# A change to a kernel

A Trainium2 kernel in raw Bass. Each change is traced through the code before it is run; then its result is given, and at the end why.

## The inputs

From the reference program:

~~~python
kernel_name = 'mk_flamingo_gated_d2_seqx_r8_1b5a06'
~~~

The reference program's inputs, by name, type and shape:

~~~text
x: float32 [8, 128, 512]
ctx_4096: float32 [8, 128, 512]
itok_BxS2_0_2047: int32 [8, 128]
g_xattn: float32 [2]
g_ffn: float32 [2]
L0_ffn_gate: float32 [8, 16]
L0_ffn_kernel: float32 [512, 512]
L0_ffn_bias: float32 [512]
L0_ffn_lora_A: float32 [16, 32, 512]
L0_ffn_lora_B: float32 [16, 512, 32]
L0_ffn_lora_A_shared: float32 [32, 512]
L0_ffn_lora_B_shared: float32 [512, 32]
L1_xattn_Wq: float32 [512, 512]
L1_xattn_Wk: float32 [512, 128]
L1_xattn_Wv: float32 [512, 128]
L1_xattn_Wo: float32 [512, 512]
L1_ffn_W_base: float32 [512, 512]
L1_ffn_b_base: float32 [512]
L1_ffn_W_gate: float32 [8, 512]
L1_ffn_W_thr: float32 [1, 512]
L1_ffn_b_thr: float32 [1]
L1_ffn_A: float32 [8, 16, 512]
L1_ffn_B: float32 [8, 512, 16]
~~~

## The kernel

This version passes the check below. Parts that the changes do not touch are left out, as marked.

~~~python
from contextlib import ExitStack
import concourse.bass as bass
import numpy as np
from concourse import mybir
ALU = mybir.AluOpType
ACT = mybir.ActivationFunctionType
AX = mybir.AxisListType
F32 = mybir.dt.float32
F32R = mybir.dt.float32r
I32 = mybir.dt.int32
P = 128
B = 8
D = 512
KC = D // P
SLOTS = 4
GROUPS = B // SLOTS
NL, R0 = 16, 32
H, G, DH = 32, 8, 16
REP = H // G
E, R1 = 8, 16
ER = E * R1
HGW = ER + E + 2
EPS = 1e-5
ROPE_THETA = 10000.0
BANKS = 8
class PsumRing:
    def __init__(self, setup, loop):
        self.place, self.before, self.count = {}, {}, [0] * BANKS
        last = self.assign(setup, False, [None] * BANKS)
        before = list(self.count)
        self.end_of_loop = self.assign(loop, True, last)
        self.per = [a - b for a, b in zip(self.count, before)]
# ... lines 33 to 48 left out
    def bank(self, name):
        return self.place[name][0]
    def nth(self, name, it):
        b, n, in_loop = self.place[name]
        return it * self.per[b] + n if in_loop else n
def setup_uses():
    u = [("GREP",)] + [("AEFF", c) for c in range(KC)] + [("LBT", c) for c in range(KC)]
    u += [("BEFF", h) for h in range(GROUPS)] + [("WBT", c) for c in range(KC)]
    u += [("AST",), ("BST",)] + [("AGT", c) for c in range(KC)] + [("MBT",)]
    return u
def loop_uses():
# ... lines 60 to 63 left out
          ("FFN0", 3), ("XT2", 1), ("Q", 0), ("KT", 0), ("Q", 1), ("QN", 0), ("XT2", 2)]
    for s in range(SLOTS + 1):
        if s:
            u.append(("MT", s - 1))
        if s == 1:
            u.append(("XT2", 3))
        if s >= 3:
            u.append(("XT3", s - 3))
        if s >= 2:
            u += [("UT", s - 2, 0), ("UT", s - 2, 1)]
        if s < SLOTS:
            u += [("QT", s, gp) for gp in range(G // 2)]
        if s >= 2:
            u.append(("CNT", s - 2))
        for g in range(G):
            if s:
                u.append(("S2", s - 1, g))
            if s < SLOTS:
                u.append(("S1", s, g))
            if s >= 2 and g == 1:
                u.append(("WO", s - 2))
            if s and g == 5:
                u.append(("PV", s - 1, 0))
        if s + 2 < SLOTS:
            u.append(("Q", s + 2))
        if s == 3:
            u += [("HG", 0), ("BASE", 0)]
        if s + 1 < SLOTS:
            u += [("KT", s + 1), ("QN", s + 1)]
        if s == SLOTS:
            u.append(("HG", 1))
        if s:
            u.append(("PV", s - 1, 1))
    u += [("BASE", 1), ("UT", 3, 0), ("UT", 3, 1), ("XT3", 2), ("CNT", 3), ("HG", 2), ("WO", 3),
          ("BASE", 2), ("HWT", 0), ("HWT", 1), ("XT3", 3), ("FREE", 0), ("FREE", 1), ("HG", 3), ("BASE", 3),
          ("HWT", 2), ("HWT", 3), ("FREE", 2), ("FREE", 3)]
    return u
HT_ORDER = ([("XT1", 0), ("XT1", 1), ("XT1", 2), ("XT1", 3), ("XT2", 0), ("XT2", 1), ("XT2", 2), ("XT2", 3)]
            + [("CNT", 0), ("XT3", 0), ("CNT", 1), ("XT3", 1), ("CNT", 2), ("XT3", 2), ("CNT", 3), ("XT3", 3)])
HT_SIDE = {("XT1", 0): 0, ("XT1", 1): 1, ("XT1", 2): 0, ("XT1", 3): 1, ("XT2", 0): 0, ("XT2", 1): 1, ("XT2", 2): 1,
           ("XT2", 3): 1, ("CNT", 0): 0, ("CNT", 1): 0, ("CNT", 2): 0, ("XT3", 0): 1, ("XT3", 1): 1, ("XT3", 2): 0,
           ("CNT", 3): 1, ("XT3", 3): 0}
XB3_ORDER = (1, 2, 0, 3)
GATE_STEPS = 11
def build(nc, x, ctx, pos, g_xattn, g_ffn, gate, w0, bias0, lora_a, lora_b, lora_as, lora_bs,
          wq, wk, wv, wo, w_base, b_base, w_gate, w_thr, b_thr, moe_a, moe_b, out):
    ring = PsumRing(setup_uses(), loop_uses())
    with ExitStack() as stack:
        def sb(name, shape, dt=F32):
            return stack.enter_context(nc.sbuf_tensor(name, [P] + shape, dt))
        def sem(name):
            return stack.enter_context(nc.semaphore(name))
        stack.enter_context(nc.allow_non_contiguous_dma(reason="small tables and LoRA factors"))
        ident = sb("ident", [P])
        mask_r = sb("mask_r", [R0])
# ... lines 119 to 121 left out
        gate_rep = sb("gate_rep", [KC, B])
        tg = sb("tg", [4])
        bthr = sb("bthr", [1])
        half_neg = sb("half_neg", [1])
# ... lines 126 to 135 left out
        w0_s = sb("w0_s", [2, KC, D], F32R)
# ... lines 137 to 147 left out
        X = sb("X", [SLOTS, D])
        XB = sb("XB", [SLOTS, D])
        C = sb("C", [SLOTS, D])
        V1 = sb("V1", [SLOTS, G, 32])
        KO = sb("KO", [SLOTS, G * DH])
        XN = sb("XN", [2, D])
        HT = sb("HT", [2, KC, 2, P], F32R)
        KT1 = sb("KT1", [2, 2, G * DH])
        KS = sb("KS", [G // 2, 2, 2, 32])
        QN = sb("QN", [2, REP * P], F32R)
        sel_q = sb("sel_q", [G // 2, 6, 32], F32R)
        PR = sb("PR", [SLOTS, P])
        QT = sb("QT", [2, G // 2, REP * P], F32R)
        KBD = sb("KBD", [2, G // 2, 2, P], F32R)
        NM = sb("NM", [REP, G])
        NMHL = sb("NMHL", [REP, 2 * G])
        MT = sb("MT", [REP * P], F32R)
        PT = sb("PT", [G, REP * P])
        CU = sb("CU", [2, REP * P])
        RS = sb("RS", [2, REP, REP])
        AXT = sb("AXT", [2, 2, P], F32R)
        HWT = sb("HWT", [2, 2, P], F32R)
# ... lines 170 to 180 left out
        QO = XB[:, 1]
# ... lines 182 to 192 left out
        psum = [stack.enter_context(nc.psum_tensor(f"bank{n}", [P, 512], F32)) for n in range(BANKS)]
        filled = [sem(f"filled{n}") for n in range(BANKS)]
        pos_in, gate_in, bias_in, lora_a_in, lora_b_in, w_kv_in, w0_in, wq_in, w_base_in, wo_in, small_in, bs_in = (
            sem(n) for n in ("pos_in", "gate_in", "bias_in", "lora_a_in", "lora_b_in", "w_kv_in", "w0_in", "wq_in",
                             "w_base_in", "wo_in", "small_in", "bs_in"))
# ... lines 198 to 209 left out
        ln_stats, ln_var, ln_eps, ln_rstd, xn_ready, resid_done = (
            sem(n) for n in ("ln_stats", "ln_var", "ln_eps", "ln_rstd", "xn_ready", "resid_done"))
# ... lines 212 to 225 left out
        def filled_at(name, it=0):
            return filled[ring.bank(name)], ring.nth(name, it) + 1
        def drained(name, it=0):
# ... lines 229 to 264 left out
        def pair_n(p, it):
            return it * (SLOTS // 2) + (p + 1)
        def ln_n(layer, s, it):
            return it * 4 * SLOTS + (layer * SLOTS + s + 1)
        def ht_n(name, it):
            return it * len(HT_ORDER) + (HT_ORDER.index(name) + 1)
        def xb3_n(s, it):
            return it * SLOTS + (XB3_ORDER.index(s) + 1)
        def slot_n(s, it):
            return it * SLOTS + (s + 1)
        block = stack.enter_context(nc.Block())
        @block.sync
        def _(sp):
# ... lines 278 to 280 left out
            for c in range(KC):
                sp.dma_start(lora_b_nat_v[:, c], lora_b_v[:, c]).then_inc(lora_b_in, 16)
            sp.dma_start(CU[:], w0_v[:, 0:2]).then_inc(w0_in, 16)
            sp.dma_start(XN[:], w0_v[:, 2:4]).then_inc(w0_in, 16)
            sp.dma_start(wo_raw, wo.rearrange("(c p) n -> p c n", p=P)).then_inc(wo_in, 16)
            sp.dma_start(wkv[:, :, 0:P], wk.rearrange("(c p) n -> p c n", p=P)).then_inc(w_kv_in, 16)
# ... lines 287 to 307 left out
            def store_group(it):
                for s in range(SLOTS):
                    sp.wait_ge(resid_done, ln_n(3, s, it))
                    sp.dma_start(out[it * SLOTS + s], XB[:, s]).then_inc(out_stored[s], 16)
# ... lines 312 to 324 left out
        def _(pool):
# ... lines 326 to 346 left out
            pool.tensor_tensor(gsel, mask_r[:].unsqueeze(1).unsqueeze(1).to_broadcast([P, KC, B, R0]),
                               gate_rep[:].unsqueeze(3).to_broadcast([P, KC, B, R0]), ALU.mult).then_inc(gsel_made, 1)
            pool.wait_ge(gates_done, 1)
            pool.wait_ge(bias_in, 32)
            for layer in range(2):
# ... lines 352 to 357 left out
            def ln_scale(layer, s, it):
                pool.wait_ge(ln_var, ln_n(layer, s, it))
                pool.tensor_tensor(ve[:, s % 2], mv[:, s % 2, 1:2], eps_t[:], ALU.add).then_inc(ln_eps, 1)
                pool.wait_ge(ln_eps, ln_n(layer, s, it))
                pool.tensor_tensor(rstd[:, s % 2], ve[:, s % 2], half_neg[:], ALU.pow).then_inc(ln_rstd, 1)
            def add_bias(layer, s, it):
                if layer == 0:
                    pool.wait_ge(resid_done, ln_n(0, s, it))
                    pool.wait_ge(out_stored[s], 16 * (it + 1))
                else:
                    pool.wait_ge(resid_done, ln_n(2, s, it))
                pool.tensor_tensor(XB[:, s], X[:, s], gbias[:, layer], ALU.add).then_inc(
                    xb3_ready if layer else xb_ready, 1)
            def rotate(dst, a, b, done):
                pool.tensor_tensor(dst[0], a[0], b[1], ALU.add).then_inc(done, 1)
                pool.tensor_tensor(dst[1], a[1], b[0], ALU.add).then_inc(done, 1)
            def k_add(s, it):
                pool.wait_ge(k_prod, 2 * slot_n(s, it))
                a, b = (KT1[:, s % 2, j].rearrange("p (g h d) -> p h g d", g=G, h=2) for j in range(2))
                o = KO[:, s].rearrange("p (g h d) -> p h g d", g=G, h=2)
                rotate([o[:, 0], o[:, 1]], [a[:, 0], a[:, 1]], [b[:, 0], b[:, 1]], ko_ready)
            def k_lo(s, it):
                pool.wait_ge(ks_hi, slot_n(s, it))
                pool.tensor_tensor(KS[:, :, :, 1], KO[:, s].rearrange("p (g n) -> p g n", n=32).unsqueeze(2)
                                   .to_broadcast([P, G // 2, 2, 32]), KS[:, :, :, 0], ALU.subtract).then_inc(ks_lo, 1)
            def q_add(s, it):
                pool.wait_ge(q_prod, 2 * slot_n(s, it))
                if s:
                    pool.wait_ge(*filled_at(("QN", s - 1), it))
                a, b = (qr[:, j].rearrange("p (g r h d) -> p h g r d", g=G, r=REP, h=2) for j in range(2))
                o = QO.rearrange("p (r g h d) -> p h g r d", g=G, r=REP, h=2)
                rotate([o[:, 0], o[:, 1]], [a[:, 0], a[:, 1]], [b[:, 0], b[:, 1]], qo_ready)
            with pool.Fori(0, GROUPS, 1) as it:
# ... lines 391 to 419 left out
                add_bias(1, 2, it)
                pool.wait_ge(*filled_at(("CNT", SLOTS - 1), it))
                add_bias(1, 0, it)
                ln_scale(3, 3, it)
                add_bias(1, 3, it)
        @block.scalar
        def _(act):
# ... lines 427 to 430 left out
            act.dma_start(wq_raw, wq.rearrange("(c p) n -> p c n", p=P)).then_inc(wq_in, 16)
            act.dma_start(tg[:, 0:2], g_xattn.unsqueeze(0).to_broadcast([P, 2])).then_inc(gates_in, 16)
            act.dma_start(tg[:, 2:4], g_ffn.unsqueeze(0).to_broadcast([P, 2])).then_inc(gates_in, 16)
            act.dma_start(bthr[:], b_thr.unsqueeze(0).to_broadcast([P, 1])).then_inc(gates_in, 16)
            act.dma_start(gbias[:, 0], bias0.unsqueeze(0).to_broadcast([P, D])).then_inc(bias_in, 16)
            act.dma_start(gbias[:, 1], b_base.unsqueeze(0).to_broadcast([P, D])).then_inc(bias_in, 16)
            act.dma_start(bs_nat, lora_bs.rearrange("(c p) r -> p c r", p=P)).then_inc(bs_in, 16)
            def copy(out_ap, in_ap):
                return act.activation(out_ap, in_ap, ACT.Copy)
            act.wait_ge(rope_args, 2)
            act.activation(rope_sin[:, :, 0], ang[:], ACT.Sin).then_inc(trig_done, 1)
            act.activation(rope_cos[:], turns[:], ACT.Sin).then_inc(trig_done, 1)
            act.wait_ge(gates_in, 48)
            act.activation(tg[:], tg[:], ACT.Tanh).then_inc(gates_done, 1)
            act.wait_ge(w0_in, 32)
            copy(w0_s[:, 0, 0:2], CU[:]).then_inc(w0_hi, 1)
            copy(w0_s[:, 0, 2:4], XN[:]).then_inc(w0_hi, 1)
            for c in range(KC):
                act.wait_ge(*filled_at(("AEFF", c)))
                copy(a_eff[:, c], psum[ring.bank(("AEFF", c))][:, 0:B * R0].rearrange("p (b r) -> p b r", b=B)
                     ).then_inc(aeff_done, 1)
            act.wait_ge(wq_in, 16)
            copy(wq_s[:, 0], wq_raw).then_inc(wq_hi, 1)
            act.wait_ge(wo_in, 16)
            copy(wo_s[:, 0], wo_raw).then_inc(wo_hi, 1)
            for c in range(KC):
                act.wait_ge(*filled_at(("WBT", c)))
                copy(wb_s[:, 0, c], psum[ring.bank(("WBT", c))][:]).then_inc(wb_hi, 1)
            act.wait_ge(*filled_at(("AST",)))
            shared_a = psum[ring.bank(("AST",))][:, 0:KC * R0].rearrange("p (c r) -> p c r", c=KC).unsqueeze(2)
            copy(a_cat[:, 0, :, 1::2], shared_a.to_broadcast([P, KC, 2, R0])).then_inc(ast_hi, 1)
            for c in range(KC):
                act.wait_ge(*filled_at(("AGT", c)))
                copy(ag_s[:, 0, c], psum[ring.bank(("AGT", c))][:, 0:HGW]).then_inc(agt_hi, 1)
            act.wait_ge(*filled_at(("MBT",)))
            copy(mb_s[:, 0], psum[ring.bank(("MBT",))][:]).then_inc(mbt_hi, 1)
            def hi_of_transposed(name, it):
                act.wait_ge(*filled_at(name, it))
                copy(HT[:, 0, :, HT_SIDE[name]], psum[ring.bank(name)][:].rearrange("p (c t) -> p c t", c=KC)
                     ).then_inc(ht_hi, 1)
            def exp0(s, it):
                act.wait_ge(max0_ready, slot_n(s, it))
                act.activation(PR[:, s], psum[ring.bank(("SIM", s))][:, 0:P], ACT.Exp, bias=smx[:, s, 0:1],
                               accum_out=smx[:, s, 1:2]).then_inc(exp0_done, 1)
            def xt0_copy(s, it):
                act.wait_ge(*filled_at(("XT0", s), it))
                act.activation(xt0[:, s % 2], psum[ring.bank(("XT0", s))][:].rearrange("p (c t) -> p c t", c=KC),
                               ACT.Copy, scale=P ** -0.5).then_inc(xt0_ready, 1)
            def a_cat_hi(p, it):
                if p:
                    act.wait_ge(*filled_at(("AX", p - 1), it))
                copy(a_cat[:, 0, :, 0::2], a_eff[:, :, bass.ds(it * SLOTS + 2 * p, 2)]).then_inc(acat_hi, 1)
            def b_cat_hi(p, it):
                act.wait_ge(braw_ready, 2 * pair_n(p, it))
                copy(b_cat[:, 0], b_raw[:]).then_inc(bcat_hi, 1)
            def keys_hi(s, it):
                act.wait_ge(ko_ready, 2 * slot_n(s, it))
                if s:
                    act.wait_ge(*filled_at(("KT", s - 1), it))
                copy(KS[:, :, :, 0].bitcast(F32R), KO[:, s].rearrange("p (g n) -> p g n", n=32).unsqueeze(2)
                     .to_broadcast([P, G // 2, 2, 32])).then_inc(ks_hi, 1)
            def value_heads(s, it):
                act.wait_ge(k_prod, 2 * slot_n(s, it))
                copy(V1[:, s, :, 0:DH], psum[ring.bank(("KV", s))][:, P:2 * P].rearrange("p (g d) -> p g d", g=G)
                     ).then_inc(v_ready, 1)
            def axt_hi_part(p, it):
                act.wait_ge(*filled_at(("AX", p), it))
                copy(AXT[:, 0], psum[ring.bank(("AX", p))][:, 0:2 * P].rearrange("p (s t) -> p s t", s=2)
                     ).then_inc(axt_hi, 1)
            def key_blocks(s, it):
                act.wait_ge(*filled_at(("KT", s), it))
                for g2 in range(2):
                    act.activation(KBD[:, s % 2, :, g2], psum[ring.bank(("KT", s))][:].rearrange(
                        "p (g t) -> p g t", g=G // 2), ACT.Copy, scale=mask_g[:, g2:g2 + 1]).then_inc(kbd_ready, 1)
            def queries_hi(s, it):
                act.wait_ge(*filled_at(("QN", s), it))
                copy(QN[:, 0], psum[ring.bank(("QN", s))][:]).then_inc(qn_hi, 1)
            def experts_to_sbuf(s, it):
                act.wait_ge(*filled_at(("HG", s), it))
                copy(hgs[s // 2][:, s % 2], psum[ring.bank(("HG", s))][:, 0:HGW]).then_inc(hg_ready, 1)
            def gate_exponentials(p, it):
                act.wait_ge(gate_args, 2 * pair_n(p, it))
                act.activation(gt[:, 2 * p:2 * p + 2], gt[:, 2 * p:2 * p + 2], ACT.Exp).then_inc(gate_exp, 1)
            def hi_of_experts(s, it):
                act.wait_ge(*filled_at(("HWT", s), it))
                copy(HWT[:, s % 2, 0], psum[ring.bank(("HWT", s))][:, 0:P]).then_inc(hwt_hi, 1)
            with act.Fori(0, GROUPS, 1) as it:
                a_cat_hi(0, it)
                for s in range(SLOTS):
                    act.wait_ge(*filled_at(("CT", s), it))
                    copy(ct[:, s], psum[ring.bank(("CT", s))][:].rearrange("p (c t) -> p c t", c=KC)).then_inc(
                        ct_ready, 1)
                xt0_copy(0, it)
# ... lines 524 to 532 left out
                keys_hi(0, it)
                hi_of_transposed(("XT1", 0), it)
                hi_of_transposed(("XT1", 1), it)
                value_heads(1, it)
                axt_hi_part(0, it)
                value_heads(2, it)
                a_cat_hi(1, it)
                hi_of_transposed(("XT1", 2), it)
                hi_of_transposed(("XT1", 3), it)
                b_cat_hi(1, it)
                axt_hi_part(1, it)
                value_heads(3, it)
                hi_of_transposed(("XT2", 0), it)
                hi_of_transposed(("XT2", 1), it)
                key_blocks(0, it)
                queries_hi(0, it)
                hi_of_transposed(("XT2", 2), it)
                for s in range(SLOTS + 1):
                    if s:
                        act.wait_ge(*filled_at(("MT", s - 1), it))
                        copy(MT[0:2 * G], psum[ring.bank(("MT", s - 1))][0:2 * G]).then_inc(mt_ready, 1)
                    if s == 1:
                        hi_of_transposed(("XT2", 3), it)
                    if s >= 3:
                        hi_of_transposed(("XT3", s - 3), it)
                    if s < SLOTS:
                        for gp in range(G // 2):
                            act.wait_ge(*filled_at(("QT", s, gp), it))
                            copy(QT[:, s % 2, gp], psum[ring.bank(("QT", s, gp))][:]).then_inc(qt_done, 1)
                    if s >= 2:
                        hi_of_transposed(("CNT", s - 2), it)
                    if s:
                        for g in range(G):
                            act.wait_ge(*filled_at(("S2", s - 1, g), it))
                            act.activation(PT[:, g], psum[ring.bank(("S2", s - 1, g))][:], ACT.Exp).then_inc(
                                exp1_done, 1)
                            if g == 3 and s + 1 < SLOTS:
                                keys_hi(s + 1, it)
                    if s == 0:
                        keys_hi(1, it)
                    if s:
                        act.wait_ge(*filled_at(("PV", s - 1, 0), it))
                        copy(CU[:, 0], psum[ring.bank(("PV", s - 1, 0))][:]).then_inc(cu_by_act, 1)
                    if s == 3:
                        experts_to_sbuf(0, it)
                    if s + 1 < SLOTS:
                        queries_hi(s + 1, it)
                        key_blocks(s + 1, it)
                experts_to_sbuf(1, it)
                hi_of_transposed(("XT3", 2), it)
                hi_of_transposed(("CNT", 3), it)
                gate_exponentials(0, it)
                experts_to_sbuf(2, it)
                hi_of_experts(0, it)
                hi_of_experts(1, it)
                hi_of_transposed(("XT3", 3), it)
                experts_to_sbuf(3, it)
                gate_exponentials(1, it)
                hi_of_experts(2, it)
                hi_of_experts(3, it)
        @block.vector
        def _(dve):
            def recip(out_ap, in_ap):
                return dve.reciprocal(out_ap, in_ap)
            round_up = 1.5 * 2.0 ** 23
            c1, c2 = 6.28125, float(np.float32(2 * np.pi - 6.28125))
            c3 = float(np.float32(2 * np.pi - 6.28125 - c2))
            below_pi = 3.1415925
            step = [0]
            def rope(ins):
                step[0] += 1
                ins.then_inc(rope_step, 1)
                dve.wait_ge(rope_step, step[0])
# ... lines 606 to 634 left out
            def minus_hi(lo_ap, whole, hi_ap):
                return dve.tensor_tensor(lo_ap, whole, hi_ap.bitcast(F32), ALU.subtract)
            for c in range(KC):
                dve.wait_ge(*filled_at(("LBT", c)))
                dve.tensor_copy(lora_b_t[:, c], psum[ring.bank(("LBT", c))][:]).then_inc(lbt_done, 1)
            dve.wait_ge(w0_hi, 2)
            minus_hi(w0_s[:, 1, 0:2], CU[:], w0_s[:, 0, 0:2]).then_inc(w0_lo, 1)
            minus_hi(w0_s[:, 1, 2:4], XN[:], w0_s[:, 0, 2:4]).then_inc(w0_lo, 1)
            dve.wait_ge(wq_hi, 1)
            minus_hi(wq_s[:, 1], wq_raw, wq_s[:, 0]).then_inc(wq_lo, 1)
# ... lines 645 to 664 left out
            minus_hi(mb_s[:, 1], psum[ring.bank(("MBT",))][:], mb_s[:, 0]).then_inc(mbt_lo, 1)
            dve.wait_ge(gates_done, 1)
            dve.wait_ge(trig_done, 2)
            dve.wait_ge(sin_signed, 1)
            dve.wait_ge(beff_done, GROUPS)
            dve.wait_ge(braw_shared, 2)
            def ln_moments(layer, s, it):
                if layer == 0:
                    dve.wait_ge(x_in[s], 16 * (it + 1))
                else:
                    dve.wait_ge(resid_done, ln_n(layer - 1, s, it))
                dve.bn_stats(stats[:, s % 2], X[:, s]).then_inc(ln_stats, 1)
                dve.wait_ge(ln_stats, ln_n(layer, s, it))
                dve.memset(wait_spot[:], 0.0)
                dve.bn_aggr(mv[:, s % 2], stats[:, s % 2]).then_inc(ln_var, 1)
            def ln_normalize(layer, s, it):
                dve.wait_ge(ln_rstd, ln_n(layer, s, it))
                if s >= 2:
                    dve.wait_ge(*filled_at((f"XT{layer}", s - 2), it))
                elif layer:
                    dve.wait_ge(*filled_at((f"XT{layer - 1}", s + 2), it))
                dve.tensor_scalar(XN[:, s % 2], X[:, s], mv[:, s % 2, 0:1], rstd[:, s % 2], ALU.subtract,
                                  ALU.mult).then_inc(xn_ready, 1)
            def lo_of_transposed(name, it):
                dve.wait_ge(ht_hi, ht_n(name, it))
                side = HT_SIDE[name]
                minus_hi(HT[:, 1, :, side], psum[ring.bank(name)][:].rearrange("p (c t) -> p c t", c=KC),
                         HT[:, 0, :, side]).then_inc(ht_lo, 1)
            def residual(layer, s, it):
                name = (("CTX0", "FFN0", "WO", "BASE")[layer], s)
                dve.wait_ge(*filled_at(name, it))
                y = psum[ring.bank(name)][:]
                if layer == 0:
                    dve.tensor_tensor(X[:, s], y, X[:, s], ALU.add).then_inc(resid_done, 1)
                elif layer == 2:
                    dve.scalar_tensor_tensor(out=X[:, s], in0=y, scalar=tg[:, 1:2], in1=X[:, s], op0=ALU.mult,
                                             op1=ALU.add).then_inc(resid_done, 1)
                elif layer == 1:
                    dve.wait_ge(xb_ready, slot_n(s, it))
                    dve.scalar_tensor_tensor(out=X[:, s], in0=y, scalar=tg[:, 2:3], in1=XB[:, s], op0=ALU.mult,
                                             op1=ALU.add).then_inc(resid_done, 1)
                else:
                    dve.wait_ge(xb3_ready, xb3_n(s, it))
                    dve.scalar_tensor_tensor(out=XB[:, s], in0=y, scalar=tg[:, 3:4], in1=XB[:, s], op0=ALU.mult,
                                             op1=ALU.add).then_inc(resid_done, 1)
            def max0(s, it):
                dve.wait_ge(*filled_at(("SIM", s), it))
                dve.tensor_reduce(smx[:, s, 0:1], psum[ring.bank(("SIM", s))][:, 0:P], AX.X, ALU.max,
                                  negate=True).then_inc(max0_ready, 1)
            def probabilities0(s, it):
                dve.wait_ge(exp0_done, slot_n(s, it))
                recip(smx[:, s, 2:3], smx[:, s, 1:2]).then_inc(sum0_inv, 1)
                dve.wait_ge(sum0_inv, slot_n(s, it))
                dve.tensor_scalar(PR[:, s], PR[:, s], smx[:, s, 2:3], tg[:, 0:1], ALU.mult, ALU.mult).then_inc(
                    p0_ready, 1)
            def a_cat_lo(p, it):
                dve.wait_ge(acat_hi, pair_n(p, it))
                minus_hi(a_cat[:, 1, :, 0::2], a_eff[:, :, bass.ds(it * SLOTS + 2 * p, 2)],
                         a_cat[:, 0, :, 0::2]).then_inc(acat_lo, 1)
            def b_raw_rows(p, it):
                if p:
                    dve.wait_ge(*filled_at(("FFN0", 2 * p - 1), it))
                for j in range(2):
                    r = R0 * (2 * p + j)
                    dve.tensor_copy(b_raw[64 * j:64 * j + R0], b_eff[r:r + R0, bass.ds(it, 1)].squeeze(1)
                                    ).then_inc(braw_ready, 1)
            def b_cat_lo(p, it):
                dve.wait_ge(bcat_hi, pair_n(p, it))
                minus_hi(b_cat[:, 1], b_raw[:], b_cat[:, 0]).then_inc(bcat_lo, 1)
            def axt_lo_part(p, it):
                dve.wait_ge(axt_hi, pair_n(p, it))
                minus_hi(AXT[:, 1], psum[ring.bank(("AX", p))][:, 0:2 * P].rearrange("p (s t) -> p s t", s=2),
                         AXT[:, 0]).then_inc(axt_lo, 1)
# ... lines 738 to 745 left out
            def k_products(s, it):
                dve.wait_ge(*filled_at(("KV", s), it))
                if s >= 2:
                    dve.wait_ge(ko_ready, 2 * slot_n(s - 2, it))
                rotate_products(psum[ring.bank(("KV", s))][:, 0:G * DH], KT1[:, s % 2, 0], KT1[:, s % 2, 1], G, s,
                                it, k_prod)
            def q_products(s, it):
                dve.wait_ge(*filled_at(("Q", s), it))
                if s:
                    dve.wait_ge(qo_ready, 2 * slot_n(s - 1, it))
                rotate_products(psum[ring.bank(("Q", s))][:], qr[:, 0], qr[:, 1], H, s, it, q_prod)
            def queries_lo(s, it):
                dve.wait_ge(qn_hi, slot_n(s, it))
                minus_hi(QN[:, 1], psum[ring.bank(("QN", s))][:], QN[:, 0]).then_inc(qn_lo, 1)
            def negative_max(s, it):
                dve.wait_ge(max1_done, it * G * SLOTS + G * (s + 1))
                dve.tensor_copy(NMHL[:, :, 0:G].bitcast(F32R), NM[:]).then_inc(nm_hi, 1)
                dve.wait_ge(nm_hi, slot_n(s, it))
                dve.tensor_tensor(NMHL[:, :, G:2 * G], NM[:], NMHL[:, :, 0:G], ALU.subtract).then_inc(nm_lo, 1)
            def attention_rows(s, half, it):
                name = ("UT", s, half)
                n = it * 2 * SLOTS + (2 * s + half + 1)
                dve.wait_ge(*filled_at(name, it))
                u = psum[ring.bank(name)][:].rearrange("p (r j w) -> p r j w", r=REP, j=REP)
                recip(RS[:, half], u[:, :, :, DH]).then_inc(rs_ready, 1)
                dve.wait_ge(rs_ready, n)
                o = cn[:, half * (D // 2):(half + 1) * (D // 2)].rearrange("p (j r d) -> p r j d", j=REP, r=REP)
                dve.tensor_tensor(o, u[:, :, :, 0:DH], RS[:, half].unsqueeze(3).to_broadcast([P, REP, REP, DH]),
                                  ALU.mult).then_inc(cn_ready, 1)
            with dve.Fori(0, GROUPS, 1) as it:
# ... lines 776 to 785 left out
                max0(1, it)
                probabilities0(0, it)
                max0(2, it)
                probabilities0(1, it)
                a_cat_lo(0, it)
                b_raw_rows(0, it)
                max0(3, it)
                probabilities0(2, it)
                probabilities0(3, it)
                for s in range(2):
                    residual(0, s, it)
                    ln_moments(1, s, it)
                b_cat_lo(0, it)
                ln_normalize(1, 0, it)
                residual(0, 2, it)
                ln_normalize(1, 1, it)
                residual(0, 3, it)
                ln_moments(1, 2, it)
                lo_of_transposed(("XT1", 0), it)
                lo_of_transposed(("XT1", 1), it)
                ln_moments(1, 3, it)
                k_products(1, it)
                ln_normalize(1, 2, it)
                axt_lo_part(0, it)
                ln_normalize(1, 3, it)
                k_products(2, it)
                a_cat_lo(1, it)
                residual(1, 0, it)
                ln_moments(2, 0, it)
                lo_of_transposed(("XT1", 2), it)
                b_raw_rows(1, it)
                lo_of_transposed(("XT1", 3), it)
                residual(1, 1, it)
                ln_moments(2, 1, it)
                b_cat_lo(1, it)
                k_products(3, it)
                axt_lo_part(1, it)
                ln_normalize(2, 0, it)
                ln_normalize(2, 1, it)
                residual(1, 2, it)
                ln_moments(2, 2, it)
                lo_of_transposed(("XT2", 0), it)
                residual(1, 3, it)
                ln_moments(2, 3, it)
                lo_of_transposed(("XT2", 1), it)
# ... lines 831 to 836 left out
                for s in range(SLOTS + 1):
# ... lines 838 to 865 left out
                    if s:
                        dve.wait_ge(*filled_at(("PV", s - 1, 1), it))
                        dve.tensor_copy(CU[:, 1], psum[ring.bank(("PV", s - 1, 1))][:]).then_inc(cu_by_dve, 1)
                    if s + 2 < SLOTS:
                        q_products(s + 2, it)
                count = [0]
                def gate_op(ins):
                    count[0] += 1
                    ins.then_inc(gate_step, 1)
                    dve.wait_ge(gate_step, it * (SLOTS // 2 * GATE_STEPS) + count[0])
                def expert_gates(p):
                    both = slice(2 * p, 2 * p + 2)
                    gates, d, t = hgs[p][:, :, ER:ER + E], gd[:, both], gt[:, both]
                    w, w_norm = gw[:, 0, both], gw[:, 1, both]
                    dve.wait_ge(hg_ready, slot_n(2 * p + 1, it))
                    gate_op(dve.tensor_reduce(d[:, :, 0], gates, AX.X, ALU.max))
                    dve.tensor_tensor(t[:, :, 0:E], gates, d[:, :, 0:1].to_broadcast([P, 2, E]),
                                      ALU.subtract).then_inc(gate_args, 1)
                    dve.tensor_scalar(t[:, :, E], hgs[p][:, :, ER + E], bthr[:], -1.0, ALU.add, ALU.mult).then_inc(
                        gate_args, 1)
                    dve.wait_ge(gate_exp, pair_n(p, it))
                    dve.tensor_scalar(d[:, :, 2], t[:, :, E], 1.0, None, ALU.add).then_inc(one_plus, 1)
                    gate_op(dve.tensor_reduce(d[:, :, 1], t[:, :, 0:E], AX.X, ALU.add))
                    dve.wait_ge(one_plus, pair_n(p, it))
                    gate_op(recip(d[:, :, 3:5], d[:, :, 1:3]))
                    gate_op(dve.tensor_tensor(w, t[:, :, 0:E], d[:, :, 3:4].to_broadcast([P, 2, E]), ALU.mult))
                    gate_op(dve.scalar_tensor_tensor(out=w, in0=d[:, :, 4:5].to_broadcast([P, 2, E]),
                                                     scalar=-1.0 / 8.0, in1=w, op0=ALU.mult, op1=ALU.add))
                    gate_op(dve.tensor_scalar(w, w, 0.0, None, ALU.max))
                    gate_op(dve.tensor_reduce(d[:, :, 5], w, AX.X, ALU.add))
                    gate_op(dve.tensor_scalar(d[:, :, 6], d[:, :, 5], 0.0, None, ALU.is_equal))
                    gate_op(dve.tensor_tensor(d[:, :, 7], d[:, :, 5], d[:, :, 6], ALU.add))
                    gate_op(recip(d[:, :, 8], d[:, :, 7]))
                    gate_op(dve.scalar_tensor_tensor(out=w_norm, in0=w, scalar=32.0 / 16.0,
                                                     in1=d[:, :, 8:9].to_broadcast([P, 2, E]), op0=ALU.mult,
                                                     op1=ALU.mult))
                    assert count[0] == (p + 1) * GATE_STEPS
                    for j in range(2):
                        h = hgs[p][:, j, 0:ER].rearrange("p (e r) -> p e r", e=E)
                        dve.tensor_tensor(h, h, w_norm[:, j].unsqueeze(2).to_broadcast([P, E, R1]),
                                          ALU.mult).then_inc(hw_ready, 1)
                def lo_of_experts(s):
                    dve.wait_ge(hwt_hi, slot_n(s, it))
                    minus_hi(HWT[:, s % 2, 1], psum[ring.bank(("HWT", s))][:, 0:P], HWT[:, s % 2, 0]).then_inc(
                        hwt_lo, 1)
                attention_rows(3, 0, it)
                attention_rows(3, 1, it)
                lo_of_transposed(("XT3", 2), it)
                lo_of_transposed(("CNT", 3), it)
                expert_gates(0)
                residual(2, 3, it)
                ln_moments(3, 3, it)
                lo_of_experts(0)
                lo_of_experts(1)
                ln_normalize(3, 3, it)
                lo_of_transposed(("XT3", 3), it)
                residual(3, 0, it)
                residual(3, 1, it)
                expert_gates(1)
                lo_of_experts(2)
                lo_of_experts(3)
                residual(3, 2, it)
                residual(3, 3, it)
        @block.tensor
        def _(pe):
            def wait_each(waits, it):
                first, now = waits(0), waits(it)
                for n, (signal, value) in enumerate(first):
                    others = [(v, m) for m, (sg, v) in enumerate(first) if sg is signal and m != n]
                    if all((value, n) > other for other in others):
                        pe.wait_ge(*now[n])
            def take(name, it=0, data=lambda it: []):
                before = ring.before[name]
                wait_each(lambda it: ([drained(before, it)] if before is not None else []) + data(it), it)
                return psum[ring.bank(name)]
            def transposes(name, pieces, it=0, data=lambda it: []):
                bank, col = take(name, it, data), 0
                for n, piece in enumerate(pieces):
                    k, m = piece.shape[0], piece.shape[1]
                    last = pe.transpose(bank[0:m, col:col + k], piece, ident[0:k, 0:k])
                    col += k
                last.then_inc(filled[ring.bank(name)], 1)
            def split_products(bank_ap, x_hl, w_hl, chunks, first=True, last=True):
                n = 0
                for c in range(chunks):
                    for i, j in ((0, 0), (1, 0), (0, 1)):
                        mm = pe.matmul(bank_ap, x_hl(i, c), w_hl(j, c), start=(first and n == 0),
                                       stop=(last and n == 3 * chunks - 1))
                        n += 1
                return mm
# ... lines 956 to 995 left out
            def contexts(s, it):
                pe.wait_ge(ctx_in[s], 16 * (it + 1))
                transposes(("CT", s), [C[:, s, c * P:(c + 1) * P] for c in range(KC)], it)
            def normalized(layer, s, it):
                pe.wait_ge(xn_ready, ln_n(layer, s, it))
                transposes((f"XT{layer}", s), [XN[:, s % 2, c * P:(c + 1) * P] for c in range(KC)], it)
            def scores0(s, it):
                bank = take(("SIM", s), it, lambda it: [(ct_ready, slot_n(s, it)), (xt0_ready, slot_n(s, it))])
                for c in range(KC):
                    mm = pe.matmul(bank[:, 0:P], xt0[:, s % 2, c], ct[:, s, c], start=(c == 0), stop=(c == KC - 1))
                mm.then_inc(filled[ring.bank(("SIM", s))], 1)
            def context0(s, it):
                pe.wait_ge(p0_ready, slot_n(s, it))
                pe.matmul(take(("CTX0", s), it)[:], PR[:, s], C[:, s], start=True, stop=True).then_inc(
                    filled[ring.bank(("CTX0", s))], 1)
            def keys_values(s, it):
                bank = take(("KV", s), it, lambda it: [(ct_ready, slot_n(s, it))])
                for c in range(KC):
                    mm = pe.matmul(bank[:, 0:2 * P], ct[:, s, c], wkv[:, c], start=(c == 0), stop=(c == KC - 1))
                mm.then_inc(filled[ring.bank(("KV", s))], 1)
            def lora_down(p, it):
                pe.wait_ge(acat_lo, pair_n(p, it))
                pe.wait_ge(ht_lo, ht_n(("XT1", 2 * p + 1), it))
                bank = take(("AX", p), it)
                split_products(bank[:, 0:2 * P], lambda i, c: a_cat[:, i, c].rearrange("p b r -> p (b r)"),
                               lambda j, c: HT[:, j, c].rearrange("p s t -> p (s t)"), KC).then_inc(
                    filled[ring.bank(("AX", p))], 1)
# ... lines 1023 to 1030 left out
            def queries(s, it):
                side = HT_SIDE[("XT2", s)]
                pe.wait_ge(wq_lo, 1)
                bank = take(("Q", s), it, lambda it: [(ht_lo, ht_n(("XT2", s), it))])
                split_products(bank[:], lambda i, c: HT[:, i, c, side], lambda j, c: wq_s[:, j, c], KC).then_inc(
                    filled[ring.bank(("Q", s))], 1)
            def keys_on_rows(s, it):
                pe.wait_ge(ks_lo, slot_n(s, it))
                transposes(("KT", s), [KS[:, gp].rearrange("p a b n -> p (a b n)") for gp in range(G // 2)], it)
            def queries_to_rows(s, it):
                pe.wait_ge(qo_ready, 2 * slot_n(s, it))
                transposes(("QN", s), [QO[:, r * P:(r + 1) * P] for r in range(REP)], it)
            def queries_on_rows(s, gp, it):
                bank = take(("QT", s, gp), it, lambda it: [(qn_lo, slot_n(s, it))])
                sel = sel_q[:, gp].rearrange("p b n -> p (b n)")
                pe.matmul(bank[:], sel[:, 0:P], QN[:, 0], start=True, stop=False)
                pe.matmul(bank[:], sel[:, 64:64 + P], QN[:, 1], start=False, stop=True).then_inc(
                    filled[ring.bank(("QT", s, gp))], 1)
            def scores_for_max(s, g, it):
                gp, m = g // 2, g % 2
                bank = take(("S1", s, g), it, lambda it: [(kbd_ready, 2 * slot_n(s, it)), drained(("QT", s, gp), it)])
                for r in range(2):
                    col = (2 * m + r) * P
                    mm = pe.matmul(bank[:, r * 2 * P:(r + 1) * 2 * P], QT[:, s % 2, gp, col:col + P],
                                   KBD[:, s % 2, gp].rearrange("p g t -> p (g t)"), start=(r == 0), stop=(r == 1),
                                   skip_group_check=True)
                mm.then_inc(filled[ring.bank(("S1", s, g))], 1)
            def max_on_rows(s, it):
                pe.wait_ge(nm_lo, slot_n(s, it))
                bank = take(("MT", s), it)
                for r in range(REP):
                    mm = pe.transpose(bank[0:2 * G, r * P:(r + 1) * P], NMHL[:, r], ident[:])
                mm.then_inc(filled[ring.bank(("MT", s))], 1)
            def scores_less_max(s, g, it):
                bank = take(("S2", s, g), it, lambda it: [(mt_ready, slot_n(s, it))])
                pe.matmul(bank[:], KBD[:, s % 2, g // 2, g % 2], QT[:, s % 2, g // 2], start=True, stop=False)
                pe.matmul(bank[:], pick_g[:, g:g + 1].to_broadcast([P, P]), MT[:], start=False, stop=True).then_inc(
                    filled[ring.bank(("S2", s, g))], 1)
            def values(s, half, it):
                bank = take(("PV", s, half), it, lambda it: [
                    (v_ready, slot_n(s, it)), (exp1_done, it * G * SLOTS + (G * s + 4 * (half + 1)))])
                for j in range(4):
                    g = 4 * half + j
                    mm = pe.matmul(bank[32 * j:32 * j + 32], V1[:, s, g], PT[:, g], start=True, stop=True)
                mm.then_inc(filled[ring.bank(("PV", s, half))], 1)
            def values_to_tokens(s, half, it):
                transposes(("UT", s, half), [CU[:, half, r * P:(r + 1) * P] for r in range(REP)], it,
                           lambda it: [(cu_by_dve if half else cu_by_act, slot_n(s, it))])
            def outputs_on_rows(s, it):
                pe.wait_ge(cn_ready, 2 * slot_n(s, it))
                transposes(("CNT", s), [cn[:, c * P:(c + 1) * P] for c in range(KC)], it)
            def attention_out(s, it):
                bank = take(("WO", s), it, lambda it: [(ht_lo, ht_n(("CNT", s), it))])
                side = HT_SIDE[("CNT", s)]
                pe.wait_ge(wo_lo, 1)
                split_products(bank[:], lambda i, c: HT[:, i, c, side], lambda j, c: wo_s[:, j, c], KC).then_inc(
                    filled[ring.bank(("WO", s))], 1)
            def experts_down(s, it):
                side = HT_SIDE[("XT3", s)]
                pe.wait_ge(agt_lo, KC)
                bank = take(("HG", s), it, lambda it: [(ht_lo, ht_n(("XT3", s), it))])
                split_products(bank[:, 0:HGW], lambda i, c: HT[:, i, c, side], lambda j, c: ag_s[:, j, c],
                               KC).then_inc(filled[ring.bank(("HG", s))], 1)
            def base(s, it):
                side = HT_SIDE[("XT3", s)]
                pe.wait_ge(wb_lo, KC)
                split_products(take(("BASE", s), it)[:], lambda i, c: HT[:, i, c, side], lambda j, c: wb_s[:, j, c],
                               KC, last=False)
            def experts_on_rows(s, it):
                pe.wait_ge(hw_ready, slot_n(s, it))
                transposes(("HWT", s), [hgs[s // 2][:, s % 2, 0:ER]], it)
            def experts_up(s, it):
                pe.wait_ge(mbt_lo, 1)
                pe.wait_ge(hwt_lo, slot_n(s, it))
                split_products(psum[ring.bank(("BASE", s))][:], lambda i, c: HWT[:, s % 2, i], lambda j, c: mb_s[:, j],
                               1, first=False).then_inc(filled[ring.bank(("BASE", s))], 1)
            with pe.Fori(0, GROUPS, 1) as it:
                for s in range(SLOTS):
# ... lines 1109 to 1127 left out
                ffn0(0, it)
                normalized(1, 2, it)
                ffn0(1, it)
                normalized(1, 3, it)
                keys_values(3, it)
                lora_down(1, it)
                ffn0(2, it)
                normalized(2, 0, it)
                ffn0(3, it)
                normalized(2, 1, it)
                queries(0, it)
                keys_on_rows(0, it)
                queries(1, it)
                queries_to_rows(0, it)
                normalized(2, 2, it)
                for s in range(SLOTS + 1):
                    if s:
                        max_on_rows(s - 1, it)
                    if s == 1:
                        normalized(2, 3, it)
                    if s >= 3:
                        normalized(3, s - 3, it)
                    if s >= 2:
                        values_to_tokens(s - 2, 0, it)
                        values_to_tokens(s - 2, 1, it)
                    if s < SLOTS:
                        for gp in range(G // 2):
                            queries_on_rows(s, gp, it)
                    if s >= 2:
                        outputs_on_rows(s - 2, it)
                    for g in range(G):
                        if s:
                            scores_less_max(s - 1, g, it)
                        if s < SLOTS:
                            scores_for_max(s, g, it)
                        if s >= 2 and g == 1:
                            attention_out(s - 2, it)
                        if s and g == 5:
                            values(s - 1, 0, it)
                    if s + 2 < SLOTS:
                        queries(s + 2, it)
                    if s == 3:
                        experts_down(0, it)
                        base(0, it)
                    if s + 1 < SLOTS:
                        keys_on_rows(s + 1, it)
                        queries_to_rows(s + 1, it)
                    if s == SLOTS:
                        experts_down(1, it)
                    if s:
                        values(s - 1, 1, it)
                base(1, it)
                values_to_tokens(3, 0, it)
                values_to_tokens(3, 1, it)
                normalized(3, 2, it)
                outputs_on_rows(3, it)
                experts_down(2, it)
                attention_out(3, it)
                base(2, it)
                experts_on_rows(0, it)
                experts_on_rows(1, it)
                normalized(3, 3, it)
                experts_up(0, it)
                experts_up(1, it)
                experts_down(3, it)
                base(3, it)
                experts_on_rows(2, it)
                experts_on_rows(3, it)
                experts_up(2, it)
                experts_up(3, it)
                wait_each(lambda it: [drained(name, it) for name in ring.end_of_loop], it)
_INS = ["x", "ctx_4096", "itok_BxS2_0_2047", "g_xattn", "g_ffn", "L0_ffn_gate", "L0_ffn_kernel", "L0_ffn_bias",
        "L0_ffn_lora_A", "L0_ffn_lora_B", "L0_ffn_lora_A_shared", "L0_ffn_lora_B_shared", "L1_xattn_Wq",
        "L1_xattn_Wk", "L1_xattn_Wv", "L1_xattn_Wo", "L1_ffn_W_base", "L1_ffn_b_base", "L1_ffn_W_gate",
        "L1_ffn_W_thr", "L1_ffn_b_thr", "L1_ffn_A", "L1_ffn_B"]
def kernel(**inputs):
# ... lines 1204 to 1207 left out
    for name in _INS:
        a = np.ascontiguousarray(inputs[name])
        arrays[f"in_{name}"] = a
        args.append(nc.dram_tensor(f"in_{name}", a.shape, mybir.dt.from_np(a.dtype), kind="ExternalInput").ap())
    args.append(nc.dram_tensor("out_0", (B, P, D), F32, kind="ExternalOutput").ap())
# ... lines 1213 to 1216 left out
~~~

## The check

Each version is built for the chip and then run in the instruction-level simulator with its race detector on. The run must end, and the outputs must be finite and agree with the reference within bounds. A version can fail by a data race, a semaphore race, a deadlock, NaN or inf, wrong values, a read of memory that it has not written, or a refusal by the build. The simulator fills memory that was never written with NaN and refuses most reads of bytes that still belong to an earlier tile. The race detector takes semaphore waits and drains, with what follows from them, as order. Queue order serves between TensorE's matmuls and transposes, except in the row-tile case below; on another engine it does not order a compute instruction's write after an earlier compute instruction's read, whatever the distance. It also counts as data races, when nothing orders them, two engines on one PSUM bank and 32-partition quadrant, reads included; two matmuls from different row tiles of one tiling mode into one bank and quadrant; and two Pool instructions in which different Q7 cores both read or both write the same 16 partitions, the cores being counted from each operand's start partition. A wait on an engine's compute instruction covers its earlier compute instructions. Most reads of SBUF or PSUM bytes last written under another tensor's name are refused, padding included.

## Change 1, to the kernel above

~~~diff
--- before.py
+++ after.py
@@ -73,14 +73,16 @@
             u += [("UT", s - 2, 0), ("UT", s - 2, 1)]
         if s < SLOTS:
             u += [("QT", s, gp) for gp in range(G // 2)]
-        if s >= 2:
+        if 2 <= s < SLOTS:
             u.append(("CNT", s - 2))
         for g in range(G):
             if s:
                 u.append(("S2", s - 1, g))
             if s < SLOTS:
                 u.append(("S1", s, g))
-            if s >= 2 and g == 1:
+            if s == SLOTS and g == 1:
+                u.append(("CNT", s - 2))
+            if s >= 2 and g == (5 if s == SLOTS else 1):
                 u.append(("WO", s - 2))
             if s and g == 5:
                 u.append(("PV", s - 1, 0))
@@ -94,8 +96,8 @@
             u.append(("HG", 1))
         if s:
             u.append(("PV", s - 1, 1))
-    u += [("BASE", 1), ("UT", 3, 0), ("UT", 3, 1), ("XT3", 2), ("CNT", 3), ("HG", 2), ("WO", 3),
-          ("BASE", 2), ("HWT", 0), ("HWT", 1), ("XT3", 3), ("FREE", 0), ("FREE", 1), ("HG", 3), ("BASE", 3),
+    u += [("XT3", 2), ("UT", 3, 0), ("UT", 3, 1), ("BASE", 1), ("HWT", 0), ("HWT", 1), ("CNT", 3), ("HG", 2),
+          ("FREE", 0), ("WO", 3), ("BASE", 2), ("XT3", 3), ("FREE", 1), ("HG", 3), ("BASE", 3),
           ("HWT", 2), ("HWT", 3), ("FREE", 2), ("FREE", 3)]
     return u
 HT_ORDER = ([("XT1", 0), ("XT1", 1), ("XT1", 2), ("XT1", 3), ("XT2", 0), ("XT2", 1), ("XT2", 2), ("XT2", 3)]
@@ -440,15 +442,15 @@
             act.wait_ge(rope_args, 2)
             act.activation(rope_sin[:, :, 0], ang[:], ACT.Sin).then_inc(trig_done, 1)
             act.activation(rope_cos[:], turns[:], ACT.Sin).then_inc(trig_done, 1)
-            act.wait_ge(gates_in, 48)
-            act.activation(tg[:], tg[:], ACT.Tanh).then_inc(gates_done, 1)
-            act.wait_ge(w0_in, 32)
-            copy(w0_s[:, 0, 0:2], CU[:]).then_inc(w0_hi, 1)
-            copy(w0_s[:, 0, 2:4], XN[:]).then_inc(w0_hi, 1)
             for c in range(KC):
                 act.wait_ge(*filled_at(("AEFF", c)))
                 copy(a_eff[:, c], psum[ring.bank(("AEFF", c))][:, 0:B * R0].rearrange("p (b r) -> p b r", b=B)
                      ).then_inc(aeff_done, 1)
+            act.wait_ge(w0_in, 32)
+            copy(w0_s[:, 0, 0:2], CU[:]).then_inc(w0_hi, 1)
+            copy(w0_s[:, 0, 2:4], XN[:]).then_inc(w0_hi, 1)
+            act.wait_ge(gates_in, 48)
+            act.activation(tg[:], tg[:], ACT.Tanh).then_inc(gates_done, 1)
             act.wait_ge(wq_in, 16)
             copy(wq_s[:, 0], wq_raw).then_inc(wq_hi, 1)
             act.wait_ge(wo_in, 16)
@@ -559,13 +561,15 @@
                         for gp in range(G // 2):
                             act.wait_ge(*filled_at(("QT", s, gp), it))
                             copy(QT[:, s % 2, gp], psum[ring.bank(("QT", s, gp))][:]).then_inc(qt_done, 1)
-                    if s >= 2:
+                    if 2 <= s < SLOTS:
                         hi_of_transposed(("CNT", s - 2), it)
                     if s:
                         for g in range(G):
                             act.wait_ge(*filled_at(("S2", s - 1, g), it))
                             act.activation(PT[:, g], psum[ring.bank(("S2", s - 1, g))][:], ACT.Exp).then_inc(
                                 exp1_done, 1)
+                            if g == 1 and s == SLOTS:
+                                hi_of_transposed(("CNT", s - 2), it)
                             if g == 3 and s + 1 < SLOTS:
                                 keys_hi(s + 1, it)
                     if s == 0:
@@ -580,11 +584,11 @@
                         key_blocks(s + 1, it)
                 experts_to_sbuf(1, it)
                 hi_of_transposed(("XT3", 2), it)
-                hi_of_transposed(("CNT", 3), it)
                 gate_exponentials(0, it)
-                experts_to_sbuf(2, it)
                 hi_of_experts(0, it)
                 hi_of_experts(1, it)
+                hi_of_transposed(("CNT", 3), it)
+                experts_to_sbuf(2, it)
                 hi_of_transposed(("XT3", 3), it)
                 experts_to_sbuf(3, it)
                 gate_exponentials(1, it)
@@ -795,7 +799,6 @@
                 for s in range(2):
                     residual(0, s, it)
                     ln_moments(1, s, it)
-                b_cat_lo(0, it)
                 ln_normalize(1, 0, it)
                 residual(0, 2, it)
                 ln_normalize(1, 1, it)
@@ -804,6 +807,7 @@
                 lo_of_transposed(("XT1", 0), it)
                 lo_of_transposed(("XT1", 1), it)
                 ln_moments(1, 3, it)
+                b_cat_lo(0, it)
                 k_products(1, it)
                 ln_normalize(1, 2, it)
                 axt_lo_part(0, it)
@@ -908,18 +912,18 @@
                     dve.wait_ge(hwt_hi, slot_n(s, it))
                     minus_hi(HWT[:, s % 2, 1], psum[ring.bank(("HWT", s))][:, 0:P], HWT[:, s % 2, 0]).then_inc(
                         hwt_lo, 1)
+                expert_gates(0)
                 attention_rows(3, 0, it)
                 attention_rows(3, 1, it)
                 lo_of_transposed(("XT3", 2), it)
+                lo_of_experts(0)
+                lo_of_experts(1)
                 lo_of_transposed(("CNT", 3), it)
-                expert_gates(0)
+                residual(3, 0, it)
                 residual(2, 3, it)
                 ln_moments(3, 3, it)
-                lo_of_experts(0)
-                lo_of_experts(1)
                 ln_normalize(3, 3, it)
                 lo_of_transposed(("XT3", 3), it)
-                residual(3, 0, it)
                 residual(3, 1, it)
                 expert_gates(1)
                 lo_of_experts(2)
@@ -1153,14 +1157,16 @@
                     if s < SLOTS:
                         for gp in range(G // 2):
                             queries_on_rows(s, gp, it)
-                    if s >= 2:
+                    if 2 <= s < SLOTS:
                         outputs_on_rows(s - 2, it)
                     for g in range(G):
                         if s:
                             scores_less_max(s - 1, g, it)
                         if s < SLOTS:
                             scores_for_max(s, g, it)
-                        if s >= 2 and g == 1:
+                        if s == SLOTS and g == 1:
+                            outputs_on_rows(s - 2, it)
+                        if s >= 2 and g == (5 if s == SLOTS else 1):
                             attention_out(s - 2, it)
                         if s and g == 5:
                             values(s - 1, 0, it)
@@ -1176,18 +1182,18 @@
                         experts_down(1, it)
                     if s:
                         values(s - 1, 1, it)
-                base(1, it)
+                normalized(3, 2, it)
                 values_to_tokens(3, 0, it)
                 values_to_tokens(3, 1, it)
-                normalized(3, 2, it)
+                base(1, it)
+                experts_on_rows(0, it)
+                experts_on_rows(1, it)
                 outputs_on_rows(3, it)
                 experts_down(2, it)
+                experts_up(0, it)
                 attention_out(3, it)
                 base(2, it)
-                experts_on_rows(0, it)
-                experts_on_rows(1, it)
                 normalized(3, 3, it)
-                experts_up(0, it)
                 experts_up(1, it)
                 experts_down(3, it)
                 base(3, it)
~~~

### Trace

1. Hunks in order.
 - `loop_uses`: CNT 2 moves into the g loop at s = 4 (g == 1) and WO 2 moves to g == 5. In the tail, XT3 2 goes first, BASE 1 after the UTs, HWT 0/1 before CNT 3, FREE 0 before WO 3, and FREE 1 after XT3 3. This touches PSUM bank placement.
 - ScalarE setup: the AEFF copies now precede the w0 copies and the Tanh (`w0_hi`, `gates_done`, `aeff_done`).
 - ScalarE loop: CNT 2 high part moves after the second Exp of s = 4.
 - ScalarE tail: `gate_exponentials(0)` and `hi_of_experts(0/1)` now precede CNT 3 and `experts_to_sbuf(2)`.
 - VectorE: `b_cat_lo(0)` moves after `ln_moments(1, 3)`.
 - VectorE tail: `expert_gates(0)` is first, `lo_of_experts(0/1)` are earlier, and `residual(3, 0)` precedes `residual(2, 3)` (`resid_done`, X, XB).
 - TensorE: the same reorder as the ring, with `experts_up(0)` before `attention_out(3)`.

2. Does the setup reorder stall? AEFF needs `gsel_made`, which Pool increments before `pool.wait_ge(gates_done, 1)`, so the printed part of Pool does not need Tanh first. VectorE does its LBT copies before `dve.wait_ge(w0_hi, 2)`. The w0 staging in CU and XN is still read by ScalarE and only later overwritten in the loop. No cycle shows in the printed lines; lines 606 to 634 and 326 to 346 are left out.

3. Do TensorE and the ring still agree? The listed order at s = 4 is S2 0, S2 1, CNT 2, S2 2 to 5, WO 2, PV 0, HG 1, PV 1. The code gives the same. Tail code: XT3 2, UT 0, UT 1, BASE 1, HWT 0, HWT 1, CNT 3, HG 2, `experts_up(0)`, WO 3, BASE 2, XT3 3, `experts_up(1)`, HG 3, BASE 3. The list has the same order, with FREE standing where `experts_up` is. `assign` is left out, so bank numbers cannot be formed.

4. Do the `ht_hi` counts hold? HT_ORDER gives CNT 2 = 13, XT3 2 = 14, CNT 3 = 15, XT3 3 = 16. ScalarE's order is XT3 1 (12), CNT 2 inside g == 1 (13), XT3 2 (14), CNT 3 (15), XT3 3 (16). VectorE's tail takes 14, 15, 16 in that order. The counts agree, and the line closing it is `return it * len(HT_ORDER) + (HT_ORDER.index(name) + 1)`.

5. Can the new tail lock up? `expert_gates(0)` waits `hg_ready` >= 2, given by `experts_to_sbuf(1)`, whose HG 1 TensorE issues before PV(3, 1). It then waits `gate_exp`. ScalarE first takes XT3 2, filled by `normalized(3, 2)`, which needs `xn_ready` from the left-out VectorE lines of the s loop. Then `hw_ready` lets HWT 0/1 through, ScalarE copies them, and `lo_of_experts(0/1)` follow. `attention_rows(3, ...)` come before, so CNT 3 can be transposed. `experts_up(0)` needs `hwt_lo` 1, which exists. `residual(3, 0)` needs `xb3_ready` >= 3 (XB3_ORDER 1, 2, 0), and Pool gives it after CNT 3 is filled, before its `ln_scale(3, 3)`. On the data dependences no cycle is visible.

6. Does the moved `b_cat_lo(0)` lose anything? It reads `b_raw` and `b_cat[:, 0]`. The next writer of `b_raw`, `b_raw_rows(1)`, comes later on VectorE and also waits FFN0 1. The XT1 low parts now in front of it rest on ScalarE's copies of XT1 0/1, not on FFN0. `ffn0` is left out, but `axt_lo_part(0)` still follows. It closes for what is printed.

7. What does the moved residual do to `resid_done`? Its values are fixed by `return it * 4 * SLOTS + (layer * SLOTS + s + 1)`. For it = 0, ln_n(2, 2) = 11, ln_n(2, 3) = 12, ln_n(3, 0) = 13, ln_n(3, 1) = 14. Each residual adds 1, so the counter names an instruction only if residuals issue in layer-then-slot order.
 - Before the change the tail was `residual(2, 3)`, then 3 0, 3 1, 3 2, 3 3, giving 12, 13, 14, 15, 16. That matches.
 - After it, `residual(3, 0)` brings the counter to 12 and `residual(2, 3)` to 13. The function `ln_n` is untouched.
 - In it = 1 the same swap happens at 28 and 29, with the totals per trip still 16.

8. Which waits now accept the wrong increment? `ln_moments(3, 3)` runs `dve.wait_ge(resid_done, ln_n(layer - 1, s, it))`, that is >= 12, right after `residual(2, 3)`. `residual(3, 0)` alone satisfies it. The next line is `dve.bn_stats(stats[:, s % 2], X[:, s])`, reading X[:, 3]. The write `scalar_tensor_tensor(out=X[:, s], ...)` of `residual(2, 3)` was issued just before on the same engine, and its own increment is the 13th.

9. Does anything else order that pair? `residual(2, 3)` itself waits only for WO 3 filled, before writing. Between it and `bn_stats` there is no other wait or drain; `ln_stats` is waited after `bn_stats`. Could same-engine order serve? The Trainium skill's Vector page says the pipeline DRAIN does not make a same-engine read-after-write safe without a semaphore, and reports a following op reading stale tail columns. The pair is therefore unordered on every schedule.

10. Other users of the shifted count. Pool's `add_bias(1, 3)` waits >= 12, but `ln_scale(3, 3)` ahead of it waits `ln_var`, which covers earlier VectorE work including `residual(2, 3)`. The store of slot 0 waits 13, which is late and safe. `drained` is left out. If it uses ln_n(2, 3) for WO 3, a later taker of that bank may be released early. If it uses ln_n(3, 0) for BASE 0 and WO 3 took that very bank, TensorE would wait for a 13 that needs WO 3. FREE 0 stands directly before WO 3, so this depends on the unseen placement rule.

11. Weighing. The queue reorders, HT counts and gate chain close on printed lines. The certain fault is the swapped residual order against `ln_n`: `bn_stats` of layer 3, slot 3 reads X[:, 3] while the write by `residual(2, 3)` is not waited for, in the first trip. A deadlock over BASE 0's bank is only possible. The forecast is a data race on X, between two VectorE instructions.

Verdict before the run: it fails with a data race (chance of passing: 4 in 100).

### Result

The version failed with a data race.

~~~text
RaceCondition: Single-core race (core 0)
READ(X) without proper synchronization with prior op WRITE(X) which is DVE instruction #248, but this READ is only synchronized with DVE instructions through #247.
Prior Instruction I-1622 : DVE TensorScalarPtr wait:S[filled6]>=R[DVE_tmp_1619] out=[dt.float32@X_set+1536:[[2048, 128], [1, 512]]] in=[dt.float32@bank6_set:[[512, 128], [1, 512]], dt.float32@tg_set+1:[[4, 128], [1, 1]], dt.float32@X_set+1536:[[2048, 128], [1, 512]]] op0=AluOpType.mult reverse0=False op1=AluOpType.add reverse1=False apply_transpose=False is_tensor_scalar_addr=False is_scalar_tensor_tensor=True is_tensor_tensor_scan=False negate_second_output=False  update:S[resid_done]++1
Current Instruction I-1624 : DVE BNStats wait:S[resid_done]>=R[DVE_tmp_1242] out=[dt.float32@stats_set+6:[[12, 128], [1, 6]]] in=[dt.float32@X_set+1536:[[2048, 128], [1, 512]]]  update:S[ln_stats]++1
~~~

## Trying a fix

Steps 7 to 9 hold: VectorE #248 is `residual(2, 3)`, #247 `residual(3, 0)`, and I-1624 is `bn_stats`, whose count of 12 comes from #247. `ln_n` is shared with other counters and likely with `drained`, so the issue order must return to it; `residual(3, 0)` can still stay early.

~~~diff
--- before.py
+++ after.py
@@ -920,7 +920,7 @@
                 lo_of_experts(1)
                 lo_of_transposed(("CNT", 3), it)
-                residual(3, 0, it)
                 residual(2, 3, it)
                 ln_moments(3, 3, it)
+                residual(3, 0, it)
                 ln_normalize(3, 3, it)
                 lo_of_transposed(("XT3", 3), it)
~~~

Increments 12 and 13 again belong to `residual(2, 3)` and `residual(3, 0)`, so `bn_stats`, `add_bias(1, 3)` and the store each wait for their own. The risk is WO 3 in BASE 0's bank, a deadlock, but the failed run filled WO 3 and likely would have stalled on that already. A bank taken by BASE 2 or XT3 3 is released in time. A fault hidden in unseen lines remains possible. Chance of passing: 84 in 100.

The patched version passed the check.

The run confirms that the restored residual order closes the race, with `FREE 0` still before WO 3; the patched version was not run on a chip. The patch cures the fault and gives up only the start of `residual(3, 0)` ahead of `residual(2, 3)` and `ln_moments(3, 3)`. The forecast's remarks on banks and on `drained` lean on left-out lines, and the run shows no more than that this placement passes the check.

## Why change 1 failed

The deciding rule is the code's count formula, `return it * 4 * SLOTS + (layer * SLOTS + s + 1)`, which names an instruction only while residuals issue in layer-then-slot order. Before the change that order held. The Trainium skill's Vector page adds that the DRAIN does not make a same-engine read-after-write safe. A chip is exposed to the same hazard; this pair was not run on one.

The trace in hindsight. The forecast was right, and steps 7 to 9, which hold, decided it. Step 3's order at s = 4 is incomplete, since in both the list and the code MT 3, XT3 1 and the two UT 2 entries stand before S2 0, and S2 6 and S2 7 stand between PV 0 and HG 1. Step 10's bank doubt rested on the left-out `drained` and `assign`. The patched version keeps `FREE 0` before WO 3 and issues `residual(3, 0)` only after the residual that needs WO 3, and it ends, so WO 3 does not wait for `residual(3, 0)`. Whether a later taker of WO 3's bank was released early under change 1 stays open, since `drained` is left out. Steps 2 and 6 leaned in part on left-out setup lines and `ffn0`; the patched version keeps both reorders, which settles them for the simulator only.

To carry over. When instructions that increment one shared counter are reordered, check against the new issue order which instructions each wait's position-based value still covers, including waits on the engine that issues them.
